# A change to a kernel

A Trainium2 kernel in raw Bass. Each change is traced through the code before it is run; then its result is given, and at the end why.

## The kernel

This version passes the check below. Parts that the changes do not touch are left out, as marked.

~~~python
from contextlib import ExitStack
import concourse.bass as bass
from concourse import mybir
from concourse.alu_op_type import AluOpType as ALU
ACT = mybir.ActivationFunctionType
AX = mybir.AxisListType
F32 = mybir.dt.float32
F32R = mybir.dt.float32r
BF16 = mybir.dt.bfloat16
I32 = mybir.dt.int32
DVE_ENGINE = mybir.EngineType.DVE
PE_ENGINE = mybir.EngineType.PE
P = 128
def graph_mixture(nc, x, src, dst, w_dis, wr, br, bn1, bn2, w1, w2, wo, bo, out):
    N, D = x.shape
    E = src.shape[0]
    Q = w_dis.shape[0]
    NE = wr.shape[1]
    KC = D // P
    NB = -(-N // P)
    TAIL = N - (NB - 1) * P
    ROW = D + Q
    MW = D + 2
    MID = (NB // 2) * P
    LN_EPS, BN_EPS, DEN_EPS = 1e-5, 1e-3, 0.01
    PAD = float(1 << 20)
    H = 2
    TE = H * P
    NT = -(-E // TE)
    TC = -(-NT // P)
    FULL = (TC - 1) * P
    LAST = NT - 1 - FULL
    ETAIL = E - (NT - 1) * TE
    SB = 4
    SUB = SB * H
    STEPS = -(-(NT + NB - 1) // SB) * SB
    NBATCH = STEPS // SB
    RING = 4
    SW = 2 * SUB
    GB = 3
    NG = (NB - 4) // GB + 2
    SIZE = [2] + [GB] * (NG - 2) + [2]
# ... lines 43 to 51 stand in the diff
        return NB - 2 - GB * g if g < NG - 1 else 0
    def due(g):
        return LEAD if g == 0 else LEAD + NE * (g - 1) + 4
    xn_table = nc.dram_tensor("xn_table", [NB * P, ROW], F32)
    dst_rows = nc.dram_tensor("dst_rows", [NBATCH, SUB * P], BF16)
    step_rows = nc.dram_tensor("step_rows", [P, NBATCH * SW], I32)
    wl_rows = nc.dram_tensor("wl_rows", [3 * NE, P, KC * D], F32)
    table_ap, rows_ap, step_ap, wl_ap = xn_table.ap(), dst_rows.ap(), step_rows.ap(), wl_rows.ap()
    top = ExitStack()
    with top:
        def sem(name):
            return top.enter_context(nc.semaphore(name))
        def sb(ctx, name, shape, dt):
            return ctx.enter_context(nc.sbuf_tensor(name, shape, dt))
# ... lines 66 to 68 left out
        bank = [top.enter_context(nc.psum_tensor(f"bank{i}", [P, 512], F32)) for i in range(8)]
# ... lines 70 to 77 left out
        q_parts = sb(top, "q_parts", [P, NB * 3 * Q], BF16)
# ... lines 79 to 83 left out
        step = sb(top, "step", [P, RING, SW], I32)
        hot_t = sb(top, "hot_t", [P, 2, SUB * P], BF16)
        rows = sb(top, "rows", [P, RING, SUB, ROW], F32)
        assert (RING, SUB) == (XB, LC)
        step_dst = step[:].bitcast(F32)
        step_in, bc_in = [sem(f"step_in{r}") for r in range(RING)], [sem(f"bc_in{u}") for u in range(2)]
# ... lines 90 to 96 stand in the diff
        with ExitStack() as pa:
            iota_s = sb(pa, "iota_s", [P, STEPS], F32)
            limit = sb(pa, "limit", [P, STEPS], F32)
            over = sb(pa, "over", [P, STEPS], F32)
            ones = sb(pa, "ones", [P, P], F32)
            tri = sb(pa, "tri", [P, P], F32)
            dst_i = sb(pa, "dst_i", [P, TC, TE], I32)
            src_i = sb(pa, "src_i", [P, TC, TE], I32)
            dst_f = sb(pa, "dst_f", [P, TC, TE], F32)
            dst_r = sb(pa, "dst_r", [P, TC, TE], F32R)
            src_r = sb(pa, "src_r", [P, TC, TE], F32R)
            blk_i = sb(pa, "blk_i", [P, 2, TC], I32)
            blk_j = sb(pa, "blk_j", [P, 2, TC], I32)
            blk_f = sb(pa, "blk_f", [P, 2, TC], F32)
            npair = sb(pa, "npair", [P, TC], F32)
            pref = sb(pa, "pref", [P, 2, TC], F32)
            scan = sb(pa, "scan", [P, TC], F32)
            zero = sb(pa, "zero", [P, TC], F32)
            t_st = sb(pa, "t_st", [P, TC], F32)
            t_en = sb(pa, "t_en", [P, TC], F32)
            t_fs = sb(pa, "t_fs", [P, TC], F32R)
            flag = sb(pa, "flag", [P, 2], F32)
# ... lines 119 to 125 stand in the diff
            wd_in = sb(pa, "wd_in", [Q, D], F32)
            wd_t = sb(pa, "wd_t", [P, KC, Q], F32)
            par_in = sb(pa, "par_in", [2 * NE, 10, P], F32)
            par = sb(pa, "par", [P, 10, 2 * NE], F32)
            xt = sb(pa, "xt", [P, 2, 2 * KC * P], F32)
            stats = sb(pa, "stats", [P, LC, 6], F32)
            mv = sb(pa, "mv", [P, CH, LC, 2], F32)
            var = sb(pa, "var", [P, CH, LC], F32)
# ... lines 134 to 136 left out
            bn_v = sb(pa, "bn_v", [P, 2, 2 * NE], F32)
# ... lines 138 to 145 left out
            rows_s, rows_d, msg_g = below[:, 0:ROW], over[:, 0:ROW], limit[:, 0:MW]
            prod_g = sb(pa, "prod_g", [P, Q], F32)
            e_g = sb(pa, "e_g", [P, 1], F32)
            hot_g = src_i[:].bitcast(F32).rearrange("p c e -> p (c e)")[:, 0:BG * P].rearrange("p (j e) -> p j e", e=P)
            g_idx, g_rows, g_used = sem("g_idx"), sem("g_rows"), sem("g_used")
# ... lines 151 to 157 stand in the diff
            n_ready, pref_done = sem("n_ready"), sem("pref_done")
            dprime, sel_ready, sel_used = sem("dprime"), sem("sel_ready"), sem("sel_used")
            evac, rowt_done, rowt_copied = sem("evac"), sem("rowt_done"), sem("rowt_copied")
            step_out, rows_out = sem("step_out"), sem("rows_out")
            part_done, bn_var, bn_sd = sem("part_done"), sem("bn_var"), sem("bn_sd")
            var_ready, sd_ready, rs_ready, xn_ready = sem("var_ready"), sem("sd_ready"), sem("rs_ready"), sem("xn_ready")
            xt_done, xt_copied, q_done, q_copied, q_split = sem("xt_done"), sem("xt_copied"), sem("q_done"), sem("q_copied"), sem("q_split")
            table_out = [sem(f"table_out{c}") for c in range(CH)]
            HW = 15
            raw_in_a = [sem(f"raw_in_a{n}") for n in range(HW)]
# ... lines 168 to 174 stand in the diff
            assert Q_AT <= NB * MW
# ... lines 176 to 182 stand in the diff
            LIMITS = len(edges_of_limits())
            def tiles(eng, body):
                value = eng.value_load(many[0:1, 0:1], min_val=0, max_val=1)
                with eng.If(value > 0):
                    with eng.Fori(0, NTG - 1) as t:
# ... lines 188 to 191 left out
            def _(sp):
                def load_x(c):
                    if CHUNK[c] == 1:
                        sp.wait_ge(cleared, 3)
                        sp.dma_start(chunk_of(c)[0:TAIL, 0, 0:D], x[(NB - 1) * P:N, :]).then_inc(x_in[c], 16)
                    else:
                        sp.dma_start(chunk_of(c)[:, :, 0:D],
                                     x[FIRST[c] * P:(FIRST[c] + CHUNK[c]) * P, :].rearrange("(b p) d -> p b d", p=P)).then_inc(x_in[c], 16)
                def store_low(first, last):
# ... lines 201 to 221 stand in the diff
                store_low(0, HW)
# ... lines 223 to 230 stand in the diff
                sp.dma_start(flat[0:whole * P, :].rearrange("(c p) e -> p c e", p=P), rows_sb[:, 0:whole, :]).then_inc(rows_out, 16)
                sp.dma_start(flat[whole * P:STEPS, :], rows_sb[0:STEPS - whole * P, whole, :]).then_inc(rows_out, 16)
                sp.wait_ge(rows_out, 32)
                for k in range(2):
                    sp.dma_start(hot_t[:, k % 2, :], rows_ap[k, :].partition_broadcast(P)).then_inc(bc_in[k % 2], 16)
            @block.gpsimd
            def _(pool):
                nc.gpsimd.memset(dst_i[:, TC - 1, :], -int(PAD)).then_inc(cleared, 1)
                nc.gpsimd.memset(src_i[:, TC - 1, :], 0).then_inc(cleared, 1)
                nc.gpsimd.memset(ones[:], 1.0).then_inc(plain, 1)
                nc.gpsimd.memset(zero[:], 0.0).then_inc(plain, 1)
                nc.gpsimd.memset(chunk_of(CH - 1), 0.0).then_inc(cleared, 1)
# ... lines 243 to 245 left out
                nc.gpsimd.affine_select(out=tri[:], in_=ones[:], compare_op=ALU.is_gt, fill=0.0, base=0,
                                        pattern=[[1, P]], channel_multiplier=-1).then_inc(consts, 1)
                nc.gpsimd.iota(iota_s[:], pattern=[[-1, STEPS]], base=STEPS - 1, channel_multiplier=0,
                               allow_small_or_imprecise_dtypes=True).then_inc(consts, 1)
                nc.gpsimd.iota(iota[:], pattern=[[1, P]], base=0, channel_multiplier=0,
                               allow_small_or_imprecise_dtypes=True).then_inc(consts, 1)
                nc.gpsimd.iota(lane[:], pattern=[[0, 1]], base=0, channel_multiplier=1,
                               allow_small_or_imprecise_dtypes=True).then_inc(consts, 1)
# ... lines 254 to 262 stand in the diff
                    nc.gpsimd.tensor_copy(w, raw_a[u]).then_inc(high_a, 1)
                    pool.wait_ge(high_a, u + 1)
# ... lines 265 to 270 stand in the diff
                    pool.sem_inc(g_turn, 1)
                    for a, c in ((src, src_c), (dst, dst_c)):
                        pool.dma_start(c[0:ne, :], a[bass.ds(t * P, ne)].rearrange("(p e) -> p e", e=1)).then_inc(g_idx, 16)
                    pool.wait_ge(g_idx, 32 * t + 32)
                    pool.sem_inc(g_turn, 1)
                    for c, rows_ in ((src_c, rows_s), (dst_c, rows_d)):
# ... lines 277 to 284 stand in the diff
                def deviations(c):
                    act.wait_ge(var_ready, c + 1)
                    A(sd[:, c, 0:CHUNK[c]], var[:, c, 0:CHUNK[c]], ACT.Sqrt).then_inc(sd_ready, 1)
                def turned(u):
                    c, i, n = PAIRS[u]
                    act.wait_ge(xt_done, u + 1)
                    after(act, q_done, u - 1)
                    nc.scalar.copy(xt[:, u % 2, 0:n * KC * P], bank[5 + u % 2][:, 0:n * KC * P]).then_inc(xt_copied, 1)
                def scores(c):
                    nb = CHUNK[c]
                    act.wait_ge(q_done, last_pair[c] + 1)
                    q = bank[7][:, 0:nb * Q].rearrange("p (b q) -> p b q", q=Q)
                    nc.scalar.mul(chunk_of(c)[:, 0:nb, D:ROW], q, 0.25).then_inc(q_copied, 1)
                def store_table(c):
# ... lines 299 to 304 stand in the diff
                    if i == 0:
                        act.wait_ge(rs_ready, c + 1)
# ... lines 307 to 317 stand in the diff
                        store_table(scored)
                        scored = None
                    if i == 2 and c >= 1:
                        scores(c - 1)
# ... lines 322 to 324 left out
                scores(CH - 2)
                turned(len(PAIRS) - 1)
                store_table(CH - 2)
                scores(CH - 1)
                store_table(CH - 1)
                act.wait_ge(low_out_a, 16 * HW)
# ... lines 331 to 345 stand in the diff
                        mm = nc.tensor.transpose(bank[1][:, n * 2 * NE:(n + 1) * 2 * NE], par_in[:, n, :], ident[0:2 * NE, 0:2 * NE])
                    mm.then_inc(part_done, 1)
                def prefixes():
                    pe.wait_ge(n_ready, 1)
                    nc.tensor.matmul(bank[2][:, 0:TC], tri[:], npair[:], start=True, stop=True)
                    nc.tensor.matmul(bank[2][:, TC:2 * TC], ones[:], npair[:], start=True, stop=True).then_inc(pref_done, 1)
                def selection(c):
                    pe.wait_ge(sel_ready, c + 1)
                    for n, lhs in enumerate((src_r[:, c, 0:P], src_r[:, c, P:TE], dst_r[:, c, 0:P], dst_r[:, c, P:TE],
                                             t_fs[:, c:c + 1].broadcast_to([P, P]))):
                        mm = nc.tensor.matmul(bank[n][:, 0:STEPS], lhs, sels[:, c, :], start=(c == 0), stop=(c == TC - 1))
                    mm.then_inc(sel_used, 1)
                def rows_turned():
                    pe.wait_ge(evac, 1)
                    for c in range(TC):
                        for h in range(H):
                            mm = nc.tensor.transpose(bank[c // 2][:, (c % 2 * H + h) * P:(c % 2 * H + h + 1) * P],
                                                     dclamp[:, h, c * P:(c + 1) * P], ident[:])
# ... lines 364 to 372 stand in the diff
                            mm = nc.tensor.transpose(bank[5 + u % 2][:, (j * KC + k) * P:(j * KC + k + 1) * P],
                                                     chunk_of(c)[:, i + j, k * P:(k + 1) * P], ident[:])
                    mm.then_inc(xt_done, 1)
                def score(u):
                    c, i, n = PAIRS[u]
# ... lines 378 to 382 left out
                    for j in range(n):
                        for k in range(KC):
                            mm = nc.tensor.matmul(bank[7][:, (i + j) * Q:(i + j + 1) * Q],
                                                  xt[:, u % 2, (j * KC + k) * P:(j * KC + k + 1) * P], wd_t[:, k, :],
                                                  start=(k == 0), stop=(k == KC - 1))
                    mm.then_inc(q_done, 1)
                for u in range(len(PAIRS) + 1):
                    if u < len(PAIRS):
# ... lines 391 to 400 stand in the diff
                        pe.wait_ge(dprime, 1)
                    if SEL <= u < SEL + TC:
                        selection(u - SEL)
                rows_turned()
# ... lines 405 to 412 left out
            def _(dve):
                done = [0]
                def link(ins):
                    done[0] += 1
                    ins.then_inc(dve_a, 1)
                    dve.wait_ge(dve_a, done[0])
                V = nc.vector
                def statistics(c):
                    nb = CHUNK[c]
                    dve.wait_ge(x_in[c], 16)
                    for j in range(nb):
                        last = V.bn_stats(stats[:, j, :], chunk_of(c)[:, j, 0:D])
                    link(last)
                    V.memset(dst_l[:], 0.0)
                    for j in range(nb):
                        last = V.bn_aggr(mv[:, c, j, :], stats[:, j, :])
                    link(last)
                    V.tensor_scalar(var[:, c, 0:nb], mv[:, c, 0:nb, 1], LN_EPS, None, ALU.add).then_inc(var_ready, 1)
                def inverse(c):
                    nb = CHUNK[c]
                    dve.wait_ge(sd_ready, c + 1)
                    link(V.reciprocal(rstd[:, c, 0:nb], sd[:, c, 0:nb]))
                    V.scalar_tensor_tensor(out=shift[:, c, 0:nb], in0=mv[:, c, 0:nb, 0], scalar=-1.0, in1=rstd[:, c, 0:nb],
                                           op0=ALU.mult, op1=ALU.mult).then_inc(rs_ready, 1)
                statistics(0)
                inverse(0)
                dve.wait_ge(wd_turned, 1)
# ... lines 440 to 462 stand in the diff
                link(V.tensor_tensor_scan(scan[:], pref[:, 1, :], zero[:], 0.0, ALU.add, ALU.add))
                link(V.tensor_scalar(flag[:, 0:1], scan[:, TC - 1:TC], float(STEPS), None, ALU.is_gt))
                link(V.tensor_tensor(scan[:], scan[:], pref[:, 1, :], ALU.subtract))
                link(V.tensor_tensor(t_st[:], scan[:], pref[:, 0, :], ALU.add))
# ... lines 467 to 490 stand in the diff
                    V.scalar_tensor_tensor(out=dclamp[:, h, 0:STEPS], in0=below[:], scalar=-float(P), in1=bank[2 + h][:, 0:STEPS],
                                           op0=ALU.mult, op1=ALU.add)
                link(V.memset(dclamp[:, :, STEPS:], -1.0))
                link(V.tensor_scalar(below[:], below[:], -float(MID // P), float(NB - 1 - MID // P), ALU.max, ALU.min))
                link(V.tensor_tensor(over[:], below[:], limit[:], ALU.subtract))
                link(V.tensor_tensor(below[:], below[:], limit[:], ALU.min))
                V.tensor_scalar(at[0:1].rearrange("p k s -> p (k s)"), below[0:1, :], float(MID // P), float(MW), ALU.add, ALU.mult)
                V.tensor_scalar(at[32:33].rearrange("p k s -> p (k s)"), below[32:33, :], float(MID // P), float(3 * Q), ALU.add, ALU.mult)
                link(V.tensor_reduce(flag[:, 1:2], over[:], AX.X, ALU.max))
                link(V.scalar_tensor_tensor(out=flag[:, 0:1], in0=flag[:, 1:2], scalar=0.5, in1=flag[:, 0:1], op0=ALU.is_gt, op1=ALU.max))
# ... lines 501 to 522 stand in the diff
                V.tensor_copy(bo_s[32:32 + NE], bo_s[0:NE].bitcast(F32))
                V.tensor_tensor(bo_s[64:64 + NE], bo_sb[:], bo_s[0:NE].bitcast(F32), ALU.subtract)
                dve.wait_ge(bn_sd, 1)
                link(V.reciprocal(bn_v[:], bn_d[:]))
                link(V.tensor_tensor(bn_s[:], pv[:, :, 1, :], bn_v[:], ALU.mult))
                link(V.tensor_tensor(bn_c[:], pv[:, :, 0, :], pv[:, :, 3, :], ALU.subtract))
                link(V.tensor_tensor(bn_c[:], bn_c[:], bn_s[:], ALU.mult))
                V.tensor_tensor(bn_c[:], bn_c[:], pv[:, :, 2, :], ALU.add)
                for c in range(0, TC, 2):
                    dve.wait_ge(rowt_done, c + 2)
                    V.tensor_copy(rows_sb[:, c:c + 2, :], bank[c // 2][:].rearrange("p (c e) -> p c e", e=TE)).then_inc(rowt_copied, 1)
                dve.wait_ge(q_copied, CH)
# ... lines 535 to 541 stand in the diff
                dve.sem_inc(g_used, 1)
                def body(t, ne):
                    n = [0]
                    def link(ins):
                        n[0] += 1
                        ins.then_inc(g_dve, 1)
                        dve.wait_ge(g_dve, t * LG + n[0])
# ... lines 549 to 555 left out
                    for c in range(NGB):
                        for j in range(BG):
                            last = V.tensor_scalar(hot_g[0:ne, j, :], iota[0:ne, :], float(j * P), dst_l[0:ne, :], ALU.add, ALU.is_equal)
                        last.then_inc(g_hot, 1)
# ... lines 560 to 562 left out
                        for j in range(BG):
                            a = acc[:, (c * BG + j) * MW:(c * BG + j + 1) * MW]
                            last = V.tensor_tensor(a, a, bank[j][:, 0:MW], ALU.add)
# ... lines 566 to 569 left out
        with ExitStack() as pc:
# ... lines 571 to 602 left out
            hot_t_ready, qd_done, weights_ready = sem("hot_t_ready"), sem("qd_done"), sem("weights_ready")
            hot_ready, msg_ready, product, added = sem("hot_ready"), sem("msg_ready"), sem("product"), sem("added")
            raw_in, wl_out, high_w, low_w = [sem(f"raw_in{n}") for n in range(RV)], [sem(f"wl_out{n}") for n in range(RW)], sem("high_w"), sem("low_w")
            wl_in = [[sem(f"wl_in{n}{u}") for u in range(2)] for n in range(3)]
            tail_zero = sem("tail_zero")
            c_in, c_var, c_sd, c_xhat, c_xt, c_xtf = (sem(n) for n in ("c_in", "c_var", "c_sd", "c_xhat", "c_xt", "c_xtf"))
            c_split, c_lg, c_sub, c_exp, c_gate = (sem(n) for n in ("c_split", "c_lg", "c_sub", "c_exp", "c_gate"))
            c_gt, c_gtf, c_gs, c_bo, c_boa = (sem(n) for n in ("c_gt", "c_gtf", "c_gs", "c_bo", "c_boa"))
            mm_1, mm_2, mm_3 = sem("mm_1"), sem("mm_2"), sem("mm_3")
            relu_1, relu_2, hi_1, hi_2 = sem("relu_1"), sem("relu_2"), sem("hi_1"), sem("hi_2")
            split_1, split_2 = sem("split_1"), sem("split_2")
            gated, c_out, dve_c = sem("gated"), sem("c_out"), sem("dve_c")
# ... lines 615 to 630 left out
            def _(sp):
                def load_step(k):
                    if k >= NBATCH:
                        return
                    if k >= RING:
                        sp.wait_ge(weights_ready, k - RING + 1)
                        sp.wait_ge(hot_ready, (k - RING + 1) * SB)
                    sp.dma_start(step[:, k % RING, :], step_ap[:, k * SW:(k + 1) * SW]).then_inc(step_in[k % RING], 16)
# ... lines 639 to 649 left out
                def load_x(g):
                    nb, rows_g = SIZE[g], group_rows(g)
                    if g == 0:
                        sp.wait_ge(tail_zero, 1)
                    else:
                        sp.wait_ge(c_xt, 2 * g)
                        sp.wait_ge(c_lg, g)
                        sp.wait_ge(c_split, g)
                    sp.dma_start(xng[:, 0:nb, :], table_ap[rows_g, 0:D].rearrange("(b p) d -> p b d", p=P)).then_inc(c_in, 16)
                    if g == 0:
                        sp.dma_start(xg[:, 0, :], x[(NB - 2) * P:(NB - 1) * P, :]).then_inc(c_in, 16)
                        sp.dma_start(xg[0:TAIL, 1, :], x[(NB - 1) * P:N, :]).then_inc(c_in, 16)
                    else:
                        sp.dma_start(xg[:, 0:nb, :], x[rows_g, :].rearrange("(b p) d -> p b d", p=P)).then_inc(c_in, 16)
                def store(g):
                    sp.wait_ge(gated, NE * (g + 1))
                    if g == 0:
                        sp.dma_start(out[(NB - 2) * P:(NB - 1) * P, :], accv[:, NB - 2, 0:D]).then_inc(c_out, 16)
                        sp.dma_start(out[(NB - 1) * P:N, :], accv[0:TAIL, NB - 1, 0:D]).then_inc(c_out, 16)
# ... lines 669 to 671 left out
                def load_raw(v):
                    u, k = divmod(v, KC)
                    if u >= NW:
                        return
                    after(sp, low_w, v - RV + 1)
                    layer, expert = name(u)
                    sp.dma_start(raw[v % RV], (w1, w2, wo)[layer][expert][k * P:(k + 1) * P, :]).then_inc(raw_in[v % RV], 16)
# ... lines 679 to 711 left out
            def _(pool):
# ... lines 713 to 717 left out
            def _(pe):
                M = nc.tensor.matmul
                def q_of_destinations(k):
# ... lines 721 to 724 left out
                    _, block_at = nc.values_load_multi_w_load_instructions(
# ... lines 726 to 731 left out
                def messages(k, s):
# ... lines 733 to 735 left out
                    pe.wait_ge(msg_ready, (n + 1) * H)
# ... lines 737 to 861 left out
            def _(act):
                A = nc.scalar.activation
                def message(k, s):
# ... lines 865 to 869 left out
                    A(rows[:, r, s, 0:D], rows[:, r, s, 0:D], ACT.Copy, scale=rows[:, r, s, D:D + 1]).then_inc(msg_ready, 1)
# ... lines 871 to 879 left out
                def relu(layer, g, e, m, mm, done):
# ... lines 881 to 883 left out
                    A(h_f[:, m, 0:T], zed[m][:, 0:T], ACT.Relu, bias=bn_c[:, layer, 2 * e + m:2 * e + m + 1],
                      scale=bn_s[:, layer, 2 * e + m:2 * e + m + 1]).then_inc(done, 1)
# ... lines 886 to 960 left out
            def _(dve):
                V = nc.vector
                links = [0]
                def link(ins):
                    links[0] += 1
                    ins.then_inc(dve_c, 1)
                    dve.wait_ge(dve_c, links[0])
# ... lines 968 to 972 left out
                def weights(k):
# ... lines 974 to 977 left out
                    dve.wait_ge(gathered[r], 16 * SUB * (k // RING + 1))
# ... lines 979 to 983 left out
                    V.tensor_scalar(rows[:, r, :, D + 1], e_sc[:], -1.0, 0.0, ALU.mult, ALU.max).then_inc(weights_ready, 1)
# ... lines 985 to 991 left out
                def places(k):
                    _, block_at = nc.values_load_multi_w_load_instructions(
# ... lines 994 to 996 left out
                def add(k, s, block_at):
# ... lines 998 to 1001 left out
                    V.tensor_tensor(a, a, prod[s % 2][:, 0:MW], ALU.add).then_inc(added, 1)
                def residual(g, stage):
# ... lines 1004 to 1006 left out
                    if stage == 0:
                        dve.wait_ge(added, due(g) * SB if due(g) < NBATCH else STEPS)
# ... lines 1009 to 1011 left out
                    if stage == 1:
                        dve.wait_ge(c_in, 32 * g + 48)
                        for j in range(nb):
                            last = V.scalar_tensor_tensor(out=a[j], in0=a[j], scalar=accv[:, b + j, D:D + 1], in1=xg[:, j, :], op0=ALU.mult, op1=ALU.add)
                        link(last)
                    if stage == 2:
                        for j in range(nb):
                            last = V.scalar_tensor_tensor(out=a[j], in0=xng[:, j, :], scalar=accv[:, b + j, D + 1:D + 2], in1=a[j], op0=ALU.mult, op1=ALU.add)
                        link(last)
                        V.memset(var3[:, 0:1], 0.0)
                    if stage == 3:
                        for j in range(nb):
                            last = V.bn_stats(st3[:, j, :], a[j])
                        link(last)
                        V.memset(var3[:, 0:1], 0.0)
                        for j in range(nb):
                            last = V.bn_aggr(mv3[:, j, :], st3[:, j, :])
                        link(last)
                        V.tensor_scalar(var3[:, 0:nb], mv3[:, 0:nb, 1], LN_EPS, None, ALU.add).then_inc(c_var, 1)
                def norm(g):
# ... lines 1032 to 1034 left out
                    for j in range(nb):
                        last = V.tensor_scalar(xg[:, j, :], accv[:, b + j, 0:D], mv3[:, j, 0:1], rs3[:, j:j + 1], ALU.subtract, ALU.mult)
                    last.then_inc(c_xhat, 1)
                def split_x(g):
# ... lines 1039 to 1042 left out
                    V.tensor_tensor(xl[:, :, 0:T], xt_f[:, :, 0:T], xh[:, :, 0:T].bitcast(F32), ALU.subtract).then_inc(c_split, 1)
                def softmax_1(g):
# ... lines 1045 to 1050 left out
                    V.tensor_tensor(l, l, lmax[:, 0:nb].unsqueeze(2).broadcast_to([P, nb, NE]), ALU.subtract).then_inc(c_sub, 1)
                def softmax_2(g):
# ... lines 1053 to 1056 left out
                    V.tensor_tensor(gate[:, g % 2, 0:nb, :], lexp[:, 0:nb, :], lmax[:, 0:nb].unsqueeze(2).broadcast_to([P, nb, NE]), ALU.mult).then_inc(c_gate, 1)
# ... lines 1058 to 1064 left out
                def low_1(g, e, m):
# ... lines 1066 to 1070 left out
                    V.tensor_tensor(h_lo[:, 0, e % 2, m, 0:T], h_f[:, m, 0:T], h_hi[:, 0, e % 2, m, 0:T].bitcast(F32), ALU.subtract).then_inc(split_1, 1)
                def low_2(g, e, m):
                    T, tau = SIZE[g] * P, g * NE + e
                    dve.wait_ge(hi_2, 2 * tau + m + 1)
                    V.tensor_tensor(h_lo[:, 1, e % 2, m, 0:T], h_f[:, m, 0:T], h_hi[:, 1, e % 2, m, 0:T].bitcast(F32), ALU.subtract).then_inc(split_2, 1)
                def biased(g, part):
                    dve.wait_ge(c_bo, parts_before(g) + part + 1)
                    for j in range(2 * part, min(SIZE[g], 2 * part + 2)):
                        a = accv[:, first_block(g) + j, 0:D]
                        last = V.tensor_tensor(a, a, misc[:, j % 2 * D:(j % 2 + 1) * D], ALU.add)
                    last.then_inc(c_boa, 1)
                def finish(g, e):
# ... lines 1083 to 1086 left out
                    for j in range(SIZE[g]):
                        a = accv[:, first_block(g) + j, 0:D]
                        last = V.scalar_tensor_tensor(out=a, in0=total[j // 2][:, j % 2 * D:(j % 2 + 1) * D], scalar=gate[:, g % 2, j, e:e + 1],
                                                      in1=a, op0=ALU.mult, op1=ALU.add)
                    last.then_inc(gated, 1)
                def low_w_(u):
                    after(dve, wl_out[u % RW], 16 * (u // RW))
                    for v in range(KC * u, KC * (u + 1)):
# ... lines 1095 to 1097 left out
                        V.tensor_tensor(low[:, u % RW, cols], raw[v % RV], wh[:, layer * NE + expert, cols].bitcast(F32), ALU.subtract).then_inc(low_w, 1)
                one_hot_t(0)
                dve.wait_ge(step_in[0], 16)
# ... lines 1101 to 1106 left out
                for k in range(LEAD):
                    if k + 1 < RING:
                        dve.wait_ge(step_in[(k + 1) % RING], 16)
# ... lines 1110 to 1124 left out
                for slot in range(SLOTS + 1):
                    k = batch_of(slot)
                    one, two, _, four = (expert_of(slot, n) for n in range(4))
# ... lines 1128 to 1192 left out
~~~

## The check

Each version is built for the chip and then run in the instruction-level simulator with its race detector on. The run must end, and the outputs must be finite and agree with the reference within bounds. A version can fail by a data race, a semaphore race, a deadlock, NaN or inf, wrong values, a read of memory that it has not written, or a refusal by the build. The simulator fills memory that was never written with NaN and refuses most reads of bytes that still belong to an earlier tile.

## Change 1, to the kernel above

~~~diff
--- before.py
+++ after.py
@@ -43,9 +43,11 @@
     TOK = GB * P
     LEAD = 3
     LC, XB = 8, 4
-    CHUNK = [LC] * (NB // LC - 1) + [LC // 2, LC // 2, 1]
+    CHUNK = [LC // 2] * 2 + [LC] * (NB // LC - 2) + [LC // 2, LC // 2, 1]
     CH = len(CHUNK)
     FIRST = [sum(CHUNK[0:c]) for c in range(CH)]
+    XC = XB + 1
+    assert FIRST[XC] == XB * LC
     assert max(MID, N - MID) <= 1 << 12 and STEPS + NB <= 1 << 12
     assert STEPS <= 512 and sum(SIZE) == NB and sum(CHUNK) == NB and 0 < ETAIL <= TE
     def first_block(g):
@@ -90,7 +92,7 @@
         gathered = [sem(f"gathered{r}") for r in range(RING)]
         def gather_batch(pool, k):
             r = k % RING
-            pool.wait_ge(step_in[r], 16 * (k // RING + 1))
+            pool.wait_ge(step_in[r], 16 * (k // RING + 1) if k >= RING else 8)
             for s in range(SUB):
                 pool.indirect_dma_start(out=rows[:, r, s, :], out_offset=None, in_=table_ap,
                                         in_offset=bass.IndirectOffsetOnAxis(ap=step[:, r, s:s + 1], axis=0)).then_inc(gathered[r], 16)
@@ -119,7 +121,7 @@
             below = sb(pa, "below", [P, STEPS], F32)
             sels = sb(pa, "sels", [P, TC, STEPS], F32R)
             dclamp = sb(pa, "dclamp", [P, H, TC * P], F32)
-            dpos = dclamp[:].rearrange("p h (c e) -> p (h c e)", e=P).rearrange("p (c e) -> p c e", e=TE)
+            dpos = dclamp[:, 0, 0:TE]
             step_all = sb(pa, "step_all", [P, NBATCH, SW], I32)
             rows_sb = sb(pa, "rows_sb", [P, TC, TE], BF16)
             bo_sb = sb(pa, "bo_sb", [NE, D], F32)
@@ -151,7 +153,7 @@
             g_turn, g_dve, g_hot, g_mm = sem("g_turn"), sem("g_dve"), sem("g_hot"), sem("g_mm")
             NGB = NB // BG
             LG = 3 + 2 * NGB
-            edges_in, small_in, x_in = sem("edges_in"), sem("small_in"), [sem(f"x_in{c}") for c in range(CH)]
+            dst_in, src_in, small_in, x_in = sem("dst_in"), sem("src_in"), sem("small_in"), [sem(f"x_in{c}") for c in range(CH)]
             wd_here, par_here, wd_turned, wd_ready = sem("wd_here"), sem("par_here"), sem("wd_turned"), sem("wd_ready")
             cleared, consts, plain, zeroed = sem("cleared"), sem("consts"), sem("plain"), sem("zeroed")
             edges_f, dve_a = sem("edges_f"), sem("dve_a")
@@ -168,7 +170,7 @@
             high_a, low_a, low_out_a = sem("high_a"), sem("low_a"), sem("low_out_a")
             raw_a = [acc[:, n * KC * D:(n + 1) * KC * D] for n in range(HW)]
             X_AT = HW * KC * D
-            ZERO_AT = 8 * KC * D
+            ZERO_AT = 11 * KC * D
             Q_AT = X_AT + (NB - XB * LC) * ROW
             x_end = acc[:, X_AT:Q_AT].rearrange("p (b r) -> p b r", r=ROW)
             q_left = [t[:].bitcast(F32).rearrange("p c e -> p (c e)")[:, 0:NB * Q].rearrange("p (b q) -> p b q", q=Q) for t in (dst_f, dst_i)]
@@ -176,7 +178,9 @@
             PAIRS = [(c, i, min(2, CHUNK[c] - i)) for c in range(CH) for i in range(0, CHUNK[c], 2)]
             last_pair = [max(u for u, p in enumerate(PAIRS) if p[0] == c) for c in range(CH)]
             def chunk_of(c):
-                return rows[:, c] if c < XB else x_end[:, FIRST[c] - XB * LC:FIRST[c] - XB * LC + CHUNK[c]]
+                if c < XC:
+                    return rows[:].rearrange("p c b r -> p (c b) r")[:, FIRST[c]:FIRST[c] + CHUNK[c]]
+                return x_end[:, FIRST[c] - XB * LC:FIRST[c] - XB * LC + CHUNK[c]]
             def edges_of_limits():
                 edge = [0] + [min(due(g) * SB, STEPS) for g in range(NG)] + [STEPS]
                 return [(g, edge[g], edge[g + 1]) for g in range(NG + 1) if edge[g] < edge[g + 1]]
@@ -201,21 +205,31 @@
                     for u in range(first, last):
                         sp.wait_ge(low_a, u + 1)
                         sp.dma_start(wl_ap[u % 3 * NE + u // 3], raw_a[u]).then_inc(low_out_a, 16)
+                def load_edges(a, t, there):
+                    sp.dma_start(t[:, 0:TC - 1, :], a[0:FULL * TE].rearrange("(c p e) -> p c e", p=P, e=TE)).then_inc(there, 16)
+                    sp.dma_start(t[0:LAST, TC - 1, :], a[FULL * TE:(NT - 1) * TE].rearrange("(p e) -> p e", e=TE)).then_inc(there, 16)
+                    sp.dma_start(t[LAST:LAST + 1, TC - 1, 0:ETAIL], a[(NT - 1) * TE:E].rearrange("(p e) -> p e", p=1)).then_inc(there, 16)
+                def load_raw(first, last):
+                    for u in range(first, last):
+                        sp.dma_start(raw_a[u].rearrange("p (k h) -> p k h", k=KC),
+                                     (w1, w2, wo)[u % 3][u // 3].rearrange("(k p) h -> p k h", p=P)).then_inc(raw_in_a[u], 16)
                 load_x(0)
                 sp.dma_start(wd_in[:], w_dis).then_inc(wd_here, 16)
+                load_x(1)
+                load_x(2)
+                sp.wait_ge(cleared, 2)
+                load_edges(dst, dst_i, dst_in)
+                load_x(3)
+                load_edges(src, src_i, src_in)
                 for m, a in enumerate((*bn1, *bn2)):
                     sp.dma_start(par_in[:, m, :], a.rearrange("e (m p) -> (e m) p", p=P)).then_inc(par_here, 16)
-                load_x(1)
-                sp.wait_ge(cleared, 2)
-                for a, t in ((dst, dst_i), (src, src_i)):
-                    sp.dma_start(t[:, 0:TC - 1, :], a[0:FULL * TE].rearrange("(c p e) -> p c e", p=P, e=TE)).then_inc(edges_in, 16)
-                    sp.dma_start(t[0:LAST, TC - 1, :], a[FULL * TE:(NT - 1) * TE].rearrange("(p e) -> p e", e=TE)).then_inc(edges_in, 16)
-                    sp.dma_start(t[LAST:LAST + 1, TC - 1, 0:ETAIL], a[(NT - 1) * TE:E].rearrange("(p e) -> p e", p=1)).then_inc(edges_in, 16)
-                for c in range(2, CH):
+                load_x(4)
+                load_raw(0, 3)
+                load_x(5)
+                load_raw(3, 6)
+                for c in range(6, CH):
                     load_x(c)
-                for u in range(HW):
-                    sp.dma_start(raw_a[u].rearrange("p (k h) -> p k h", k=KC),
-                                 (w1, w2, wo)[u % 3][u // 3].rearrange("(k p) h -> p k h", p=P)).then_inc(raw_in_a[u], 16)
+                load_raw(6, HW)
                 sp.dma_start(bo_sb[:], bo).then_inc(small_in, 16)
                 sp.dma_start(wr_sb[:], wr.rearrange("(k p) e -> p k e", p=P)).then_inc(small_in, 16)
                 sp.dma_start(br_sb[:], br.partition_broadcast(P)).then_inc(small_in, 16)
@@ -223,8 +237,6 @@
                 sp.wait_ge(evac, 1)
                 sp.dma_start(step_ap, step_all[:].rearrange("p k w -> p (k w)")).then_inc(step_out, 16)
                 sp.wait_ge(step_out, 16)
-                for k in range(RING):
-                    sp.dma_start(step[:, k % RING, :], step_ap[:, k * SW:(k + 1) * SW]).then_inc(step_in[k % RING], 16)
                 sp.wait_ge(rowt_copied, -(-TC // 2))
                 flat = rows_ap.rearrange("k (s e) -> (k s) e", e=TE)
                 whole = STEPS // P
@@ -254,9 +266,10 @@
                 for g, first, last in edges_of_limits():
                     top_block = NB - 1 if g == 0 else first_block(g - 1) - 1
                     nc.gpsimd.memset(limit[:, first:last], float(top_block - MID // P)).then_inc(consts, 1)
-                pool.wait_ge(edges_in, 96)
+                pool.wait_ge(dst_in, 48)
+                nc.gpsimd.tensor_scalar(dst_r[:], dst_i[:], -float(MID), None, ALU.add).then_inc(edges_f, 1)
+                pool.wait_ge(src_in, 48)
                 nc.gpsimd.tensor_scalar(src_r[:], src_i[:], -float(MID), None, ALU.add).then_inc(edges_f, 1)
-                nc.gpsimd.tensor_scalar(dst_r[:], dst_i[:], -float(MID), None, ALU.add).then_inc(edges_f, 1)
                 for u in range(HW):
                     w = wh[:, u % 3 * NE + u // 3, :]
                     pool.wait_ge(raw_in_a[u], 16)
@@ -265,6 +278,8 @@
                     nc.gpsimd.tensor_tensor(raw_a[u].bitcast(F32R), raw_a[u], w.bitcast(F32), ALU.subtract).then_inc(low_a, 1)
                 for c in range(CH):
                     pool.wait_ge(table_out[c], 16)
+                pool.wait_ge(q_split, 1)
+                gather_batch(pool, 0)
                 pool.wait_ge(evac, 1)
                 def body(t, ne):
                     pool.wait_ge(g_used, t + 1)
@@ -277,8 +292,6 @@
                         pool.indirect_dma_start(out=rows_[0:ne, :], out_offset=None, in_=table_ap,
                                                 in_offset=bass.IndirectOffsetOnAxis(ap=c[0:ne, :], axis=0)).then_inc(g_rows, 16)
                 tiles(pool, body)
-                pool.wait_ge(q_split, 1)
-                gather_batch(pool, 0)
             @block.scalar
             def _(act):
                 A = nc.scalar.activation
@@ -299,6 +312,8 @@
                     act.wait_ge(q_copied, c + 1)
                     act.dma_start(table_ap[FIRST[c] * P:(FIRST[c] + CHUNK[c]) * P, :].rearrange("(b p) r -> p b r", p=P),
                                   chunk_of(c)).then_inc(table_out[c], 16)
+                AT = {0: (1,), 3: (2,), 7: (3,), 10: (4,), 14: (5,), 18: (6,), 20: (7, 8)}
+                assert sorted(sum(AT.values(), ())) == list(range(1, CH))
                 deviations(0)
                 scored = None
                 for u, (c, i, n) in enumerate(PAIRS):
@@ -307,11 +322,9 @@
                     for j in range(i, i + n):
                         last = A(chunk_of(c)[:, j, 0:D], chunk_of(c)[:, j, 0:D], ACT.Identity, bias=shift[:, c, j:j + 1], scale=rstd[:, c, j:j + 1])
                     last.then_inc(xn_ready, 1)
-                    if i == 4 and c < XB:
-                        deviations(c + 1)
-                    if i == 6 and c == XB:
-                        for n in range(XB + 1, CH):
-                            deviations(n)
+                    for n in AT.get(u, ()):
+                        deviations(n)
+                    if u == len(PAIRS) - 3:
                         act.wait_ge(bn_var, 1)
                         A(bn_d[:], bn_v[:], ACT.Sqrt).then_inc(bn_sd, 1)
                     if scored is not None:
@@ -331,15 +344,18 @@
                 A(acc[:, 0:ZERO_AT], ones[:, 0:1].broadcast_to([P, ZERO_AT]), ACT.Copy, scale=0.0).then_inc(zeroed, 1)
             @block.tensor
             def _(pe):
-                WARM, SEL = 1, 19
+                SEL = 18
                 pe.wait_ge(plain, 1)
                 pe.wait_ge(consts, 2)
-                for n in range(8):
-                    nc.tensor.matmul(bank[3][:], ones[:], ones[:, 0:1].broadcast_to([P, 512]), start=True, stop=True)
+                def active(n):
+                    for _ in range(n):
+                        nc.tensor.matmul(bank[3][:], ones[:], ones[:, 0:1].broadcast_to([P, 512]), start=True, stop=True)
+                active(5)
                 pe.wait_ge(wd_here, 16)
                 for k in range(KC):
                     mm = nc.tensor.transpose(bank[0][:, k * Q:(k + 1) * Q], wd_in[:, k * P:(k + 1) * P], ident[0:Q, 0:Q])
                 mm.then_inc(wd_turned, 1)
+                active(2)
                 def parameters():
                     pe.wait_ge(par_here, 16 * 10)
                     for n in range(10):
@@ -364,9 +380,13 @@
                         mm.then_inc(rowt_done, 1)
                 def turn(u):
                     c, i, n = PAIRS[u]
+                    if i == 0 and 2 <= c < XC:
+                        active(2)
+                    elif 1 <= u < SEL:
+                        nc.tensor.matmul(bank[3][:, 0:256], ones[:], ones[:, 0:1].broadcast_to([P, 256]), start=True, stop=True)
                     pe.wait_ge(xn_ready, u + 1)
                     after(pe, xt_copied, u - 1)
-                    if WARM <= u and not SEL <= u < SEL + TC:
+                    if u >= SEL + TC:
                         nc.tensor.matmul(bank[5 + u % 2][:, 0:256], ones[:], ones[:, 0:1].broadcast_to([P, 256]), start=True, stop=True)
                     for j in range(n):
                         for k in range(KC):
@@ -391,10 +411,10 @@
                         turn(u)
                     if u >= 1:
                         score(u - 1)
-                    if u == 4:
-                        parameters()
                     if u == 9:
                         prefixes()
+                    if u == 11:
+                        parameters()
                     if u == SEL - 1:
                         pe.wait_ge(edges_f, 2)
                         pe.wait_ge(bn_var, 1)
@@ -440,23 +460,24 @@
                 V.tensor_copy(wd_t[:].rearrange("p k q -> p (k q)"), bank[0][:, 0:KC * Q]).then_inc(wd_ready, 1)
                 statistics(1)
                 inverse(1)
-                dve.wait_ge(edges_in, 96)
-                link(V.tensor_copy(dst_f[:], dst_i[:]))
-                link(V.tensor_scalar(dpos, dst_f[:], 0.0, 2 * PAD, ALU.is_lt, ALU.mult))
-                link(V.tensor_tensor(dpos, dpos, dst_f[:], ALU.add))
-                V.tensor_reduce(blk_i[:, 0, :], dpos, AX.X, ALU.min)
-                link(V.tensor_reduce(blk_i[:, 1, :], dst_f[:], AX.X, ALU.max))
+                statistics(2)
+                dve.wait_ge(dst_in, 48)
+                end_f = dst_f[:, TC - 1, :]
+                link(V.tensor_copy(end_f, dst_i[:, TC - 1, :]))
+                link(V.tensor_scalar(dpos, end_f, 0.0, 2 * PAD, ALU.is_lt, ALU.mult))
+                link(V.tensor_tensor(dpos, dpos, end_f, ALU.add))
+                V.tensor_reduce(blk_i[:, 0, TC - 1:TC], dpos, AX.X, ALU.min)
+                V.tensor_reduce(blk_i[:, 1, :], dst_i[:], AX.X, ALU.max)
+                inverse(2)
+                statistics(3)
+                link(V.tensor_reduce(blk_i[:, 0, 0:TC - 1], dst_i[:, 0:TC - 1, :], AX.X, ALU.min))
                 link(V.tensor_scalar(blk_j[:], blk_i[:], 7, None, ALU.arith_shift_right))
                 link(V.tensor_copy(blk_f[:], blk_j[:]))
                 link(V.tensor_scalar(blk_f[:, 1, :], blk_f[:, 1, :], -1.0, 1.0, ALU.max, ALU.add))
                 link(V.tensor_tensor(npair[:], blk_f[:, 1, :], blk_f[:, 0, :], ALU.subtract))
                 V.tensor_scalar(npair[:], npair[:], 0.0, None, ALU.max).then_inc(n_ready, 1)
-                statistics(2)
-                inverse(2)
-                dve.wait_ge(part_done, 1)
-                link(V.tensor_copy(par[:].rearrange("p a b -> p (a b)"), bank[1][:, 0:160]))
-                pv = par[:].rearrange("p (l n) m -> p l n m", l=2)
-                V.tensor_scalar(bn_v[:], pv[:, :, 4, :], BN_EPS, None, ALU.add).then_inc(bn_var, 1)
+                inverse(3)
+                statistics(4)
                 dve.wait_ge(pref_done, 1)
                 dve.wait_ge(plain, 2)
                 link(V.tensor_copy(pref[:].rearrange("p a c -> p (a c)"), bank[2][:, 0:2 * TC]))
@@ -467,24 +488,48 @@
                 V.scalar_tensor_tensor(out=t_fs[:], in0=blk_f[:, 0, :], scalar=-float(MID // P), in1=t_st[:],
                                        op0=ALU.add, op1=ALU.subtract).then_inc(dprime, 1)
                 link(V.tensor_tensor(t_en[:], t_st[:], npair[:], ALU.add))
-                statistics(3)
-                inverse(3)
-                statistics(4)
                 inverse(4)
-                for c in range(XB + 1, CH):
-                    statistics(c)
-                for c in range(XB + 1, CH):
-                    inverse(c)
+                statistics(5)
                 dve.wait_ge(consts, 5 + LIMITS)
                 for c in range(TC):
+                    if c == 2:
+                        inverse(5)
                     if c >= 1:
                         dve.wait_ge(sel_ready, c)
-                    link(V.tensor_scalar(below[:], iota_s[:], t_en[:, c:c + 1], None, ALU.is_lt))
+                    link(V.scalar_tensor_tensor(out=below[:], in0=iota_s[:], scalar=t_en[:, c:c + 1], in1=ones[:, 0:1].broadcast_to([P, STEPS]),
+                                                op0=ALU.is_lt, op1=ALU.mult))
                     V.scalar_tensor_tensor(out=sels[:, c, :], in0=iota_s[:], scalar=t_st[:, c:c + 1], in1=below[:],
                                            op0=ALU.is_ge, op1=ALU.mult).then_inc(sel_ready, 1)
+                for c in range(XC + 1, CH):
+                    statistics(c)
+                inverse(XC + 1)
+                dve.wait_ge(part_done, 1)
+                link(V.tensor_copy(par[:].rearrange("p a b -> p (a b)"), bank[1][:, 0:160]))
+                pv = par[:].rearrange("p (l n) m -> p l n m", l=2)
+                V.tensor_scalar(bn_v[:], pv[:, :, 4, :], BN_EPS, None, ALU.add).then_inc(bn_var, 1)
+                def split_q(b, q, done):
+                    qp = q_parts[:].rearrange("p (b t q) -> p b t q", t=3, q=Q)[:, b]
+                    rest, keep = (t[:, b] for t in q_left)
+                    link(V.tensor_copy(qp[:, :, 0, :], q))
+                    link(V.tensor_tensor(rest, q, qp[:, :, 0, :], ALU.subtract))
+                    link(V.tensor_copy(qp[:, :, 1, :], rest))
+                    link(V.tensor_tensor(keep, rest, qp[:, :, 1, :], ALU.subtract))
+                    V.tensor_copy(qp[:, :, 2, :], keep).then_inc(q_split, 1)
+                    dve.wait_ge(q_split, done)
+                dve.wait_ge(edges_f, 2)
+                dve.wait_ge(q_copied, XC)
+                split_q(slice(0, XB * LC), rows[:].rearrange("p c b r -> p (c b) r")[:, :, D:ROW], 1)
+                for c in range(XC + 2, CH):
+                    inverse(c)
                 dve.wait_ge(sel_used, TC)
                 steps_of = step_all[:].rearrange("p k (a s h) -> p k a s h", a=2, h=H)
                 in_steps = lambda a: a.rearrange("p (k s) -> p k s", s=SB)
+                near = step[:].rearrange("p k (a s h) -> p k a s h", a=2, h=H)
+                for h in range(H):
+                    last = V.tensor_scalar(near[:, :, 0, :, h], in_steps(bank[h][:, 0:STEPS])[:, 0:RING], float(MID), None, ALU.add)
+                link(last)
+                for r in range(RING):
+                    dve.sem_inc(step_in[r], 8)
                 link(V.tensor_tensor(below[:], iota_s[:], bank[4][:, 0:STEPS], ALU.add))
                 for h in range(H):
                     V.tensor_scalar(steps_of[:, :, 0, :, h], in_steps(bank[h][:, 0:STEPS]), float(MID), None, ALU.add)
@@ -501,22 +546,16 @@
                 V.tensor_copy(many[:], flag[:, 0:1])
                 link(V.tensor_scalar(flag[:, 1:2], flag[:, 0:1], 16384.0, None, ALU.mult))
                 for h in range(H):
+                    last = V.tensor_scalar(near.bitcast(F32)[:, :, 1, :, h], in_steps(dclamp[:, h, 0:STEPS])[:, 0:RING], flag[:, 1:2], float(P), ALU.add, ALU.min)
+                link(last)
+                for h in range(H):
                     V.tensor_scalar(steps_of.bitcast(F32)[:, :, 1, :, h], in_steps(dclamp[:, h, 0:STEPS]), flag[:, 1:2], float(P), ALU.add, ALU.min)
                 for h in range(H):
                     last = V.tensor_scalar(dclamp[:, h, 0:STEPS], dclamp[:, h, 0:STEPS], flag[:, 1:2], float(P), ALU.add, ALU.min)
                 last.then_inc(evac, 1)
-                def split_q(b, q, done):
-                    qp = q_parts[:].rearrange("p (b t q) -> p b t q", t=3, q=Q)[:, b]
-                    rest, keep = (t[:, b] for t in q_left)
-                    link(V.tensor_copy(qp[:, :, 0, :], q))
-                    link(V.tensor_tensor(rest, q, qp[:, :, 0, :], ALU.subtract))
-                    link(V.tensor_copy(qp[:, :, 1, :], rest))
-                    link(V.tensor_tensor(keep, rest, qp[:, :, 1, :], ALU.subtract))
-                    V.tensor_copy(qp[:, :, 2, :], keep).then_inc(q_split, 1)
-                    dve.wait_ge(q_split, done)
-                dve.wait_ge(edges_f, 2)
-                dve.wait_ge(q_copied, XB)
-                split_q(slice(0, XB * LC), rows[:].rearrange("p c b r -> p (c b) r")[:, :, D:ROW], 1)
+                dve.wait_ge(evac, 1)
+                for r in range(RING):
+                    dve.sem_inc(step_in[r], 8)
                 dve.wait_ge(small_in, 48)
                 link(V.memset(bo_s[:].bitcast(F32), 0.0))
                 link(V.tensor_copy(bo_s[0:NE], bo_sb[:]))
@@ -535,7 +574,7 @@
                 split_q(slice(XB * LC, NB), x_end[:, :, D:ROW], 2)
                 dve.wait_ge(low_out_a, 16 * HW)
                 V.memset(acc[:, ZERO_AT:X_AT], 0.0)
-                for c in range(XB, CH):
+                for c in range(XC, CH):
                     dve.wait_ge(table_out[c], 16)
                 link(V.memset(acc[:, X_AT:], 0.0))
                 dve.wait_ge(zeroed, 1)
~~~

### Trace

1. Inventory, in diff order.
- `CHUNK` becomes two 4-block chunks plus eights; `XC`, `FIRST` and an assert follow.
- `gather_batch` waits for 8 when k < RING.
- `dpos` shrinks to `dclamp[:, 0, 0:TE]`.
- `edges_in` splits into `dst_in` and `src_in`.
- `ZERO_AT` moves to 11*KC*D.
- `chunk_of` slices flattened `rows`.
- SP loads are reordered, and its four loads of `step` are removed.
- Pool does dst before src, and gathers batch 0 before `evac`.
- ACT takes `deviations` from `AT`, and `bn_sd` moves.
- PE moves its filler matmuls at u < SEL to `bank[3]`, sets SEL = 18 and runs `parameters` at u = 11.
- DVE reorders statistics, block ranges, `bn_var` and `split_q`, and writes `step` through `near`.
- The `table_out` wait starts at XC.

2. Sizes. `AT` must name 1..CH-1, and it names 1..8, so CH = 9. Then NB//8 - 2 = 4 and NB = 49. CHUNK = [4,4,8,8,8,8,4,4,1], with sum 49. FIRST = 0,4,8,16,24,32,40,44,48, and FIRST[5] = 32 = XB*LC, as asserted. `rows` holds 32 blocks. `x_end` holds 17, and chunks 5..8 are 8+4+4+1 = 17. `stats` has LC = 8 entries and the largest chunk is 8. PAIRS: c0 is u0-1, c1 u2-3, c2 u4-7, c3 u8-11, c4 u12-15, c5 u16-19, c6 u20-21, c7 u22-23, c8 u24.

3. Input loads. `sp.wait_ge(cleared, 2)` stands before both edge loads, so the memsets of `dst_i` and `src_i` are complete. `load_x(8)` waits for cleared 3. Each edge semaphore gets three increments of 16 = 48, the value waited for. Raw loads 0..14 use their own `raw_in_a[u]` and disjoint `raw_a` parts. Chunk 5 starts at X_AT, after raw part 14.

4. Block ranges. Does any later read expect the whole of `dst_f`? Printed reads use only `end_f`, then `q_left` writes `rest` before reading it. The minimum of columns 0:TC-1 comes straight from `dst_i`, where no padding lies; the last column keeps the 2*PAD correction. The maximum over negative padding is harmless. `blk_i[:, 1, :]` is unlinked, but a later linked DVE instruction precedes the shift, and the VectorE queue is strict FIFO. Both `blk_i` halves are written before `blk_j`. `dpos` needs 256 columns of TC*128. The loop over pairs `c:c + 2` implies TC even, so it fits.

5. Deadlock, early part. `inverse(1)` needs sd_ready 2: ACT u0 calls `deviations(1)`. `inverse(2)` needs 3: ACT u3, after var_ready 3 from `statistics(2)`, which DVE issues before `inverse(2)`; u2 needs rs_ready 2, already given. `inverse(3)` needs 4: ACT u7, with `statistics(3)` earlier. PE u9 `prefixes` needs xn_ready 10, so rs_ready 4, given before DVE waits on `pref_done`. `inverse(4)` needs ACT u10 and var_ready 5, also given earlier.

6. Deadlock, middle. `statistics(5)` precedes the selection loop. At c = 2, `inverse(5)` needs ACT u14, which needs rs_ready 5: given. This requires TC of at least 3. E is not printed; STEPS <= 512 with NB = 49 allows TC up to 4, and the edge count stays unseen. TC = 4 is consistent with that bound, though not proved.

7. Can PE u17 lock up? It waits for `bn_var`, which DVE now gives after `inverse(6)`. That needs sd_ready 7 from ACT u18. PE has already issued `turn(17)` and `score(16)` when it waits, so xt_done is 18. ACT at u17 does `scores(4)`, needing q_done 16, supplied by `score(15)` at PE u16. ACT u18 reaches `deviations(6)` with var_ready 7 given by `statistics(6)`. The exact place of `turned` is left out; either placement beside it needs at most xt_done 18. The cycle is not closed.

8. Deadlock, end. `split_q` 1 needs q_copied 5, from u17. `inverse(7)` and `inverse(8)` need ACT u20, where both deviations run; u20 itself needs rs_ready 7 from `inverse(6)`. Only then does DVE wait for `sel_used` TC. PE at u22 needs rs_ready 8, already given. ACT u22 waits for `bn_var`, given too.

9. PSUM. Filler in `bank[3]` runs at u < 18, and `selection(0)` with start=True follows at u18 on the same engine, whose matmuls complete in program order. `parameters` writes `bank[1]` at u11; DVE copies it before `bn_var`, and PE waits for `bn_var` at u17 before selection overwrites it. The later filler in banks 5/6 stays behind `after(pe, xt_copied, u - 1)`. `near` reads banks 0 and 1 after `sel_used`, and `rows_turned` waits for `evac`.

10. `step` protocol. `near[:, :, 0]` writes columns 0..7 of each of four slots, links, then adds 8 to each semaphore. `gather_batch(0)` reads `step[:, 0, s:s+1]`, s = 0..7, after 8. DVE's later write takes columns 8..15, so it does not touch bytes the gather reads. The second 8 makes 16, after `evac`. The load of batch 4 makes 32, equal to 16*(4//4+1). Can a DMA increment satisfy a wait for 8 early? Batch 4 waits `weights_ready` 1, later than batch 0's gather; batch 5 likewise follows batch 1. The Trainium skill's DMA page advises a dedicated semaphore, zero at first DMA use; here the value is 16 and settled. That warning leaves a small doubt.

11. Early gather. It overwrites blocks 0..7 of `rows`. Pool waits for every `table_out`, which follows q_copied and hence the transposes, and for `q_split` 1, whose read covers all 32 blocks. Unselected steps yield index MID, valid. No printed DVE step before `evac` waits on this gather, so no cycle.

12. `split_q` writes `dst_i` and `dst_f`. Pool's read of `dst_i` is covered by `dve.wait_ge(edges_f, 2)`, and no printed wait uses 1, so the swapped order is harmless. q_copied XC = 5 covers chunks 0..4. The second split waits for q_copied CH.

13. Mask with `ones`: Pool wrote it before `plain` 2, waited for earlier by DVE. is_lt times 1.0 is unchanged in value, and both SBUF inputs start at partition 0.

14. Zeroing. ACT covers 0:ZERO_AT after `low_out_a`, DVE covers ZERO_AT:X_AT, then X_AT onward after table_out 5..8. Chunk 4 now lies in `rows`, so XC is the right start. No gap remains.

15. Weighing. No fault follows from the printed lines. The riskiest access is the early gather through `near`, closed by `link(last)` before `dve.sem_inc(step_in[r], 8)` and by the `table_out` and `q_split` waits. The residual doubts are TC and the mixed semaphore. The forecast is a pass.

Verdict before the run: it passes the check (chance of passing: 80 in 100).

### Result

The version passed the check. It also gave the right result on a Trainium2 chip.

## Why change 1 passed

A near version failed with a data race:

~~~text
RaceCondition: Single-core race (core 0)
WRITE(dclamp) without proper synchronization with prior op READ(dclamp) which is DVE instruction #187, but this WRITE is only synchronized with DVE instructions through #185.
Prior Instruction I-1303 : DVE TensorScalarPtr out=[dt.float32@step_set+8:[[64, 128], [16, 4], [2, 4]]] in=[dt.float32@dclamp_set:[[1024, 128], [1, 16]], dt.float32@flag_set+1:[[2, 128], [1, 1]], 128] op0=AluOpType.add reverse0=False op1=AluOpType.min reverse1=False apply_transpose=False is_tensor_scalar_addr=False is_scalar_tensor_tensor=False is_tensor_tensor_scan=False negate_second_output=False 
[cut]
~~~

From that version to this one:

~~~diff
--- before.py
+++ after.py
@@ -547,6 +547,8 @@
                 link(V.tensor_scalar(flag[:, 1:2], flag[:, 0:1], 16384.0, None, ALU.mult))
                 for h in range(H):
+                    last = V.tensor_scalar(near.bitcast(F32)[:, :, 1, :, h], in_steps(dclamp[:, h, 0:STEPS])[:, 0:RING], flag[:, 1:2], float(P), ALU.add, ALU.min)
+                link(last)
+                for h in range(H):
                     V.tensor_scalar(steps_of.bitcast(F32)[:, :, 1, :, h], in_steps(dclamp[:, h, 0:STEPS]), flag[:, 1:2], float(P), ALU.add, ALU.min)
-                    V.tensor_scalar(near.bitcast(F32)[:, :, 1, :, h], in_steps(dclamp[:, h, 0:STEPS])[:, 0:RING], flag[:, 1:2], float(P), ALU.add, ALU.min)
                 for h in range(H):
                     last = V.tensor_scalar(dclamp[:, h, 0:STEPS], dclamp[:, h, 0:STEPS], flag[:, 1:2], float(P), ALU.add, ALU.min)
~~~

The place nearest to breaking is the second half of `near`. It reads `dclamp` just before the last loop rewrites `dclamp` in place with `V.tensor_scalar(dclamp[:, h, 0:STEPS], dclamp[:, h, 0:STEPS], ...)`.

The near version issued the `near` reads inside the `steps_of` loop, with no link after them. Its message names the pair. The read is DVE #187, with output `step_set+8`, columns 8 onward of each slot. The write of `dclamp` was synchronized with DVE only through #185, likely the link on `flag[:, 1:2]`. Here both `near` reads come first, and `link(last)` makes DVE wait for them before the `steps_of` reads and the write. The rule comes from the message: the checker wants the write ordered after that earlier read, and same-engine issue order did not suffice.

The `steps_of` reads of `dclamp` still have no link before the write, and the checker accepts them. Neither the message nor the Trainium skill says why.

The same link completes columns 8 to 15 of the four `step` slots. After the wait on `evac`, a second `dve.sem_inc(step_in[r], 8)` brings each semaphore to 16. The index half is protected separately by its own `link(last)` before the first 8, which is the value `gather_batch` waits for. Removing only that first link was not run.

The trace in hindsight. Step 10 comes closest: it checks the index half of `near`, its link and the 8 + 8 = 16 count. For the second half it checks only which columns are written ("columns 8..15"). It does not ask what orders the read of `dclamp` before the in-place write, which is the hazard the near version met. Step 15 likewise names the first link.

Step 6 left TC open. The message settles it: `dclamp` has 1024 elements per partition, which is H*TC*P with H = 2 and P = 128, so TC = 4 and `inverse(5)` is reached. The pass settles step 10's doubt about the mixed semaphore for this kernel. Step 7 rested on the left-out place of `turned`, though it tried both placements beside it.

To carry over. When a VectorE read of a buffer is added shortly before an in-place rewrite of that buffer, and it reads fewer columns than the rewrite, as the `near` read does, check that a wait covering that read, or an explicit drain, stands before the rewrite, as well as checking who consumes the new output.
